# A change to a kernel

A Trainium2 kernel in Tile. Each change is traced through the code before it is run; then its result is given, and at the end why.

## The inputs

From the reference program:

~~~python
kernel_name = 'mk_decoder_postln_d1_seqx_r8_986c12'
~~~

The reference program's inputs, by name, type and shape:

~~~text
x: float32 [8, 128, 512]
ctx_4096: float32 [8, 128, 512]
mask_BxSxS2_ff0: float32 [8, 128, 128]
L0_attn_w_qkv: float32 [1536, 512]
L0_attn_b_qkv: float32 [1536]
L0_attn_w_out: float32 [512, 512]
L0_attn_b_out: float32 [512]
L0_xattn_wq: float32 [512, 4096]
L0_xattn_wk: float32 [512, 1024]
L0_xattn_wv: float32 [512, 1024]
L0_xattn_wo: float32 [4096, 512]
L0_ffn_gate_w: float32 [512, 8]
L0_ffn_up_w: float32 [512, 1024]
L0_ffn_down_w: float32 [1024, 512]
L0_ffn_fc1_w: float32 [512, 256]
L0_ffn_fc2_w: float32 [256, 512]
L0_ffn_expert_w: float32 [256, 256]
L0_ffn_ln_gamma: float32 [512]
L0_ffn_ln_beta: float32 [512]
~~~

## The kernel

This version passes the check below.

~~~python
from contextlib import ExitStack
import numpy as np
import concourse.bass as bass
import concourse.tile as tile
from concourse import mybir
from concourse._compat import with_exitstack
F32 = mybir.dt.float32
F32R = mybir.dt.float32r
BF16 = mybir.dt.bfloat16
AF = mybir.ActivationFunctionType
ALU = mybir.AluOpType
PSUM = bass.MemoryType.PSUM
DRAM = bass.MemoryType.DRAM
P = 128
B, S, D = 8, 128, 512
NT = B * S
KC = D // P
NH, HD = 32, 16
NG, GH = 8, 4
EPS = 1e-5
def bc(ap, axis, n):
    v = ap.unsqueeze(axis)
    shape = list(v.shape)
    shape[axis] = n
    return v.broadcast_to(shape)
@with_exitstack
def decoder_layer(ctx: ExitStack, tc: tile.TileContext, a, out):
    nc = tc.nc
    const = ctx.enter_context(tc.tile_pool(name="const", bufs=1))
    stage = ctx.enter_context(tc.tile_pool(name="stage", bufs=4))
    act = ctx.enter_context(tc.tile_pool(name="act", bufs=4))
    tok = ctx.enter_context(tc.tile_pool(name="tok", bufs=9))
    small = ctx.enter_context(tc.tile_pool(name="small", bufs=4))
    dram = ctx.enter_context(tc.tile_pool(name="scratch", bufs=1, space=DRAM))
    ps = ctx.enter_context(tc.tile_pool(name="ps", bufs=1, space=PSUM))
    nc.scalar.preload_act_table_set("natural_log_exp_and_others")
    eps = const.tile([P, 1], F32, name="eps")
    nc.vector.memset(eps, EPS)
    def col(name, src, n):
        t = const.tile([P, n], F32, name=name)
        nc.sync.dma_start(out=t, in_=src)
        return t
    def row(pool, name, src):
        t = pool.tile([P, D], F32, name=name)
        nc.sync.dma_start(out=t, in_=src.partition_broadcast(P))
        return t
    def f(t):
        return t.bitcast(F32)
    def split(src, hi, lo, lo_eng=None):
        nc.scalar.copy(hi, src)
        (lo_eng or nc.vector).tensor_tensor(lo, src, f(hi), ALU.subtract)
    def load_split(src, hi, lo, lo_eng=None, shape=None):
        shape = list(shape or src.shape)
        r = stage.tile([P, 512], F32, tag="raw", name="raw")
        n = 1
        for s in shape[1:]:
            n *= s
        v = r[:, :n]
        if len(shape) == 3:
            v = v.rearrange("p (a b) -> p a b", a=shape[1])
        nc.sync.dma_start(out=v, in_=src)
        split(v, hi, lo, lo_eng or nc.gpsimd)
    def mm3(po, pairs):
        n = len(pairs)
        for i, ((wh, wl), (xh, xl)) in enumerate(pairs):
            nc.tensor.matmul(po, wh, xh, start=i == 0, stop=False)
            nc.tensor.matmul(po, wh, xl, start=False, stop=False)
            nc.tensor.matmul(po, wl, xh, start=False, stop=i == n - 1)
    def psum(tag, bufs, n=512):
        return ps.tile([P, n], F32, tag=tag, bufs=bufs, name=f"ps_{tag}")
    def feature_major(src, pool, tag, bufs, halves, hf):
        hi = pool.tile([P, KC, 512], F32R, tag=tag, bufs=bufs, name="xT_h")
        lo = pool.tile([P, KC, 512], F32R, tag=tag, bufs=bufs, name="xT_l")
        for kc in range(KC):
            load_split(
                src[kc * P : (kc + 1) * P, hf * 512 : (hf + 1) * 512],
                hi[:, kc, :],
                lo[:, kc, :],
                nc.vector,
            )
        halves.append((hi, lo))
    def rstd_of(mv, name):
        v = mv[:, 1:2]
        r = small.tile([P, 1], F32, tag="rs0", name=f"{name}_r0")
        nc.scalar.activation(r, v, AF.Ln, bias=eps)
        nc.scalar.activation(r, r, AF.Exp, scale=-0.5)
        ve = small.tile([P, 1], F32, tag="rs1", name=f"{name}_ve")
        nc.vector.tensor_scalar(ve, v, EPS, -0.5, ALU.add, ALU.mult)
        t = small.tile([P, 1], F32, tag="rs2", name=f"{name}_t")
        nc.vector.tensor_scalar(t, r, r, ve, ALU.mult, ALU.mult)
        o = small.tile([P, 1], F32, tag="rs3", name=f"{name}_r")
        nc.vector.tensor_scalar(o, t, 1.5, r, ALU.add, ALU.mult)
        return o
    def moments(src, name):
        st = small.tile([P, 6], F32, tag="bst", name=f"{name}_st")
        nc.vector.bn_stats(st, src)
        mv = small.tile([P, 2], F32, tag="bmv", name=f"{name}_mv")
        nc.vector.bn_aggr(mv, st)
        return mv[:, 0:1], rstd_of(mv, name)
    def layernorm(dst, src, name):
        mean, r = moments(src, name)
        nc.vector.tensor_scalar(dst, src, mean, r, ALU.subtract, ALU.mult)
    def transpose4(src, tag, bufs):
        pt = psum(tag, bufs)
        for c in range(4):
            nc.tensor.transpose(pt[:, c * P : (c + 1) * P], src[:, c * P : (c + 1) * P], ident)
        return pt.rearrange("p (c n) -> p c n", c=4)
    def transpose_split(src, hi, lo, tag, bufs):
        split(transpose4(src, tag, bufs), hi, lo)
    zero = const.tile([P, 256], BF16, name="zero")
    nc.vector.memset(zero, 0.0)
    pz = psum("w", 1)
    for _ in range(14):
        nc.tensor.matmul(pz[:, 0:256], zero[:, 0:P], zero, start=True, stop=True)
    kscr = dram.tile([NG, 2, P, 512], F32, name="kscr")
    vscr = dram.tile([B, S, NG * P], F32, name="vscr")
    qscr = dram.tile([4, 2, 2, P, 512], F32, name="qscr")
    sscr = dram.tile([4, 2, 2, P, 512], F32, name="sscr")
    def rope(sw, pq, cos, sin, dst):
        nc.scalar.copy(sw[0:64, :], pq[64:128, :])
        nc.scalar.copy(sw[64:128, :], pq[0:64, :])
        v = lambda x: x.rearrange("p (b n) -> p b n", b=4)
        nc.vector.tensor_tensor(v(dst), v(pq), bc(cos, 1, 4), ALU.mult)
        nc.gpsimd.tensor_tensor(v(sw), v(sw), bc(sin, 1, 4), ALU.mult)
        nc.vector.tensor_tensor(dst, dst, sw, ALU.add)
    saw = tc.alloc_tile_pool(name="saw", bufs=1, side="right")
    ce = tc.alloc_tile_pool(name="ce", bufs=1)
    with tc.tile_pool(name="kv", bufs=1) as kv:
        cT, WK, WV = [], [], []
        def load_wk(g):
            wh = kv.tile([P, KC, P], F32R, tag="wk", bufs=16, name="wk_h")
            wl = kv.tile([P, KC, P], F32R, tag="wk", bufs=16, name="wk_l")
            load_split(a["wk"][:, g * P : (g + 1) * P].rearrange("(kc p) n -> p kc n", p=P), wh, wl, nc.vector)
            WK.append((wh, wl))
        def load_wv(c):
            wh = kv.tile([P, KC, 512], F32R, tag="wv", bufs=4, name="wv_h")
            wl = kv.tile([P, KC, 512], F32R, tag="wv", bufs=4, name="wv_l")
            for kc in range(KC):
                load_split(a["wv"][kc * P : (kc + 1) * P, c * 512 : (c + 1) * 512],
                           wh[:, kc, :], wl[:, kc, :], nc.vector)
            WV.append((wh, wl))
        def k_unit(hf, g):
            wh, wl = WK[g]
            pk = psum("a", 2)
            mm3(pk, [((wh[:, kc, :], wl[:, kc, :]), (cT[hf][0][:, kc, :], cT[hf][1][:, kc, :])) for kc in range(KC)])
            t = kv.tile([P, 512], F32, tag="rope_t", bufs=2, name="rope_t")
            rope(kv.tile([P, 512], F32, tag="rope_s", bufs=2, name="rope_s"), pk, cos_k, sin_k, t)
            nc.sync.dma_start(out=kscr[g, hf], in_=t)
        def v_unit(b, c):
            wh, wl = WV[c]
            xh, xl = cT[b // 4]
            sl = slice((b % 4) * P, (b % 4 + 1) * P)
            pv = psum("a", 2)
            mm3(pv, [((xh[:, kc, sl], xl[:, kc, sl]), (wh[:, kc, :], wl[:, kc, :])) for kc in range(KC)])
            vs = kv.tile([P, 512], F32, tag="vs", bufs=3, name="vs")
            nc.scalar.copy(vs, pv)
            nc.sync.dma_start(out=vscr[b, :, c * 512 : (c + 1) * 512], in_=vs)
        load_wk(0)
        feature_major(a["ctxT"], kv, "ctx", 4, cT, 0)
        load_wk(1)
        cos_k = col("cos_k", a["c_cos_k"], S)
        sin_k = col("sin_k", a["c_sin_k"], S)
        load_wv(0)
        for g in range(2, 5):
            load_wk(g)
        load_wv(1)
        for g in range(5, NG):
            load_wk(g)
        feature_major(a["ctxT"], kv, "ctx", 4, cT, 1)
        k_unit(0, 0)
        for g in range(1, NG):
            k_unit(0, g)
            v_unit((g - 1) % 4, (g - 1) // 4)
        k_unit(1, 0)
        v_unit(3, 1)
        for g in range(1, NG):
            k_unit(1, g)
            v_unit(4 + (g - 1) % 4, (g - 1) // 4)
        v_unit(7, 1)
    cos_q = col("cos_q", a["c_cos_q"], S)
    sin_q = col("sin_q", a["c_sin_q"], S)
    ident = col("ident", a["c_ident"], P)
    x1T = []
    x1 = []
    sd = tc.alloc_tile_pool(name="sd", bufs=1, side="right", reuse_waits="tile")
    sa = tc.alloc_tile_pool(name="sa", bufs=1, reuse_waits="tile")
    xT = []
    wv_h = saw.tile([P, KC, 512], F32R, tag="wbig", bufs=2, name="wv_h")
    wv_l = saw.tile([P, KC, 512], F32R, tag="wbig", bufs=2, name="wv_l")
    for kc in range(KC):
        load_split(a["wqkvT"][kc * P : (kc + 1) * P, 2 * D : 3 * D], wv_h[:, kc, :], wv_l[:, kc, :])
    feature_major(a["xT"], act, "act", 4, xT, 0)
    feature_major(a["xT"], act, "act", 4, xT, 1)
    bq = col("bqk", a["b_qkv"][0 : 2 * D].rearrange("(t p) -> p t", p=P), 8)
    bv = row(saw, "bv", a["b_qkv"][2 * D : 3 * D])
    bo = row(sd, "bo", a["b_out"])
    W = {}
    def load_wqk(t):
        W[t] = []
        for j in range(2):
            wh = saw.tile([P, KC, P], F32R, tag="wqk", bufs=4, name="wqk_h")
            wl = saw.tile([P, KC, P], F32R, tag="wqk", bufs=4, name="wqk_l")
            c0 = j * D + t * P
            load_split(a["wqkvT"][:, c0 : c0 + P].rearrange("(kc p) n -> p kc n", p=P), wh, wl)
            W[t].append((wh, wl))
    load_wqk(0)
    NK = 2
    kS = []
    for i in range(NK):
        t = sa.tile([96, 16, 2 * S], F32R, name=f"kS{i}")
        nc.gpsimd.memset(f(t), 0.0)
        kS.append(t)
    def qk_unit(t, hf, j):
        wh, wl = W[t][j]
        pq = psum("a", 2)
        mm3(pq, [((wh[:, kc, :], wl[:, kc, :]), (xT[hf][0][:, kc, :], xT[hf][1][:, kc, :])) for kc in range(KC)])
        h = sa.tile([P, 512], F32R, tag="qk", bufs=4, name="qk_h")
        l = sa.tile([P, 512], F32R, tag="qk", bufs=4, name="qk_l")
        bcol = bq[:, j * 4 + t : j * 4 + t + 1]
        nc.scalar.activation(h, pq, AF.Identity, bias=bcol)
        nc.vector.scalar_tensor_tensor(l, pq, bcol, f(h), ALU.add, ALU.subtract)
        for z, x in enumerate((h, l)):
            nc.sync.dma_start(out=(sscr if j else qscr)[t, hf, z], in_=f(x))
    for j in range(2):
        qk_unit(0, 0, j)
    VW = 32
    V = sa.tile([P, B, NH * 18 + VW - 18], F32, name="V")
    nc.gpsimd.memset(V, 1.0)
    for b in range(B):
        xh, xl = xT[b // 4]
        sl = slice((b % 4) * P, (b % 4 + 1) * P)
        pv = psum("a", 2)
        mm3(pv, [((xh[:, kc, sl], xl[:, kc, sl]), (wv_h[:, kc, :], wv_l[:, kc, :])) for kc in range(KC)])
        v3 = lambda x: x.rearrange("p (h d) -> p h d", h=NH)
        nc.vector.tensor_tensor(v3(V[:, b, 0 : NH * 18])[:, :, 0:16], v3(pv), v3(bv), ALU.add)
    for j in range(2):
        qk_unit(0, 1, j)
    O = [tok.tile([P, D], F32, tag="tok", name="O") for _ in range(B)]
    units = [(t, b) for t in range(4) for b in range(B)]
    AL, QS, KS, PR, PT, OT, OS = {}, {}, {}, {}, {}, {}, {}
    AO = psum("o", 1)
    def load_stack(k):
        t, hf = k // 2, k % 2
        if hf == 0:
            AL[t] = sa.tile([P, 8, S], F32, tag="alibi", bufs=2, name="alibi")
            nc.sync.dma_start(out=AL[t], in_=a["c_alibi"][:, t * 8 : (t + 1) * 8, :])
        qs = sa.tile([96, 4, 512], F32R, tag="qs", bufs=2, name="qs")
        for blk, z in enumerate((0, 0, 1)):
            nc.sync.dma_start(
                out=f(qs)[blk * 32 : blk * 32 + 32],
                in_=qscr[t, hf, z].rearrange("(r j) n -> r j n", j=4))
        QS[t, hf] = qs
        ks = kS[k % NK]
        for blk, z in enumerate((0, 1, 0)):
            for s in range(2):
                p0 = blk * 32 + s * 16
                nc.sync.dma_start(
                    out=f(ks)[p0 : p0 + 16, :, s * S : (s + 1) * S],
                    in_=sscr[t, hf, z, s * 64 : s * 64 + 64].rearrange("(d j) (b n) -> d (j b) n", j=4, b=4))
        KS[t, hf] = ks
    def sA(n):
        t, b = units[n]
        qs, ks, al = QS[t, b // 4], KS[t, b // 4], AL[t]
        nm = small.tile([P, 8], F32, tag="nm", name="nm")
        ns = sa.tile([P, 8, S], F32, tag="ns", bufs=2, name="ns")
        for jj in range(2):
            pS = psum("s", 2)
            for j in range(2):
                nc.tensor.matmul(
                    pS[:, j * 256 : j * 256 + 256], qs[:, jj * 2 + j, (b % 4) * S : (b % 4 + 1) * S],
                    ks[:, (jj * 2 + j) * 4 + b % 4, :], start=True, stop=True)
            for h4 in range(4):
                h = jj * 4 + h4
                nc.vector.tensor_tensor_reduce(
                    ns[:, h, :], pS[:, h4 * S : (h4 + 1) * S], al[:, h, :],
                    -0.25, 3.0e38, ALU.add, ALU.min, nm[:, h : h + 1])
            hs = slice(jj * 4, jj * 4 + 4)
            nc.gpsimd.tensor_tensor(ns[:, hs, :], ns[:, hs, :], bc(nm[:, hs], 2, S), ALU.subtract)
            nc.scalar.activation(ns[:, hs, :], ns[:, hs, :], AF.Exp, scale=-1.0)
        PR[n] = ns
    def sB(n):
        pT = sa.tile([P, 8, S], F32, tag="pT", bufs=2, name="pT")
        for j in range(2):
            sl = slice(j * 4, j * 4 + 4)
            nc.scalar.copy(pT[:, sl, :], transpose4(PR[n][:, sl, :].rearrange("p h n -> p (h n)"), "t", 2))
        PT[n] = pT
    def sC(n):
        t, b = units[n]
        pO = AO[:, 0:256]
        for z in range(2):
            for j in range(4):
                h = z * 4 + j
                c0 = (t * 8 + h) * 18
                nc.tensor.matmul(pO[32 * j : 32 * j + 32, z * S : z * S + S], V[:, b, c0 : c0 + VW], PT[n][:, h, :],
                                 start=True, stop=True)
        oS = sa.tile([P, 256], F32, tag="oS", bufs=2, name="oS")
        nc.scalar.copy(oS, pO)
        OS[n] = oS
    def sE(n):
        t, b = units[n]
        pT = AO[:, 256:512]
        for z in range(2):
            nc.tensor.transpose(pT[:, z * S : z * S + S], OS[n][:, z * S : z * S + S], ident)
        o3 = pT.rearrange("p (h d) -> p h d", d=32)
        rc = small.tile([P, 8], F32, tag="rc", name="rc")
        nc.vector.reciprocal(rc, o3[:, :, 16])
        nc.vector.tensor_tensor(
            O[b][:, t * P : (t + 1) * P].rearrange("p (h d) -> p h d", d=16), o3[:, :, 0:16], bc(rc, 2, 16), ALU.mult)
    WOUT = []
    def load_wout():
        wh = saw.tile([P, KC, 512], F32R, tag="wbig", bufs=2, name="wout_h")
        wl = saw.tile([P, KC, 512], F32R, tag="wbig", bufs=2, name="wout_l")
        for kc in range(KC):
            load_split(a["woutT"][kc * P : (kc + 1) * P, :], wh[:, kc, :], wl[:, kc, :])
        WOUT.extend((wh, wl))
    RES = {}
    def sD0(b):
        res = sd.tile([P, D], F32, tag="res", bufs=2, name="res")
        nc.sync.dma_start(out=res, in_=a["x"][b])
        nc.gpsimd.tensor_tensor(res, res, bo, ALU.add)
        RES[b] = res
    def sD1(b):
        if b % 4 == 0:
            x1T.append((act.tile([P, KC, 512], F32R, tag="act", bufs=4, name="x1T_h"),
                        act.tile([P, KC, 512], F32R, tag="act", bufs=4, name="x1T_l")))
        oh = sd.tile([P, KC, P], F32R, tag="oth", bufs=1, name="oT_h")
        ol = sd.tile([P, KC, P], F32R, tag="otl", bufs=1, name="oT_l")
        transpose_split(O[b], oh, ol, "w", 1)
        OT[b] = oh, ol
    def sD2(b):
        oh, ol = OT[b]
        wh, wl = WOUT
        res = RES[b]
        po = psum("a", 2)
        mm3(po, [((oh[:, kc, :], ol[:, kc, :]), (wh[:, kc, :], wl[:, kc, :])) for kc in range(KC)])
        nc.vector.tensor_tensor(res, po, res, ALU.add)
        xb = tok.tile([P, D], F32, tag="tok", name="x1")
        layernorm(xb, res, "ln1")
        x1.append(xb)
    def sD3(b):
        sl = slice((b % 4) * P, (b % 4 + 1) * P)
        transpose_split(x1[b], x1T[b // 4][0][:, :, sl], x1T[b // 4][1][:, :, sl], "w", 1)
    NU = len(units)
    for k in range(NK):
        load_stack(k)
    def drain(n):
        if 0 <= n - 30 < B:
            sD3(n - 30)
        if 0 <= n - 28 < B:
            sD2(n - 28)
        if 0 <= n - 27 < B:
            sD1(n - 27)
        if 0 <= n - 26 < B:
            sD0(n - 26)
    NUC = NG * B
    POOLS = {"ce": ce}
    KINDS = {
        "wq0": ("ce", 4), "wq1": ("ca", 4), "k": ("ca", 3), "v": ("ca", 6), "ns": ("ca", 3), "pt": ("ca", 4),
        "ot": ("ca", 4), "rope_s": ("ca", 2), "q": ("ca", 10), "wo0": ("ca", 8), "fy": ("ca", 4), "fz": ("ca", 2),
        "wo1": ("cb", 8), "fx": ("cb", 10),
    }
    def ct(kind, name, shape=(P, 512), dtype=F32R):
        pool, n = KINDS[kind]
        return POOLS[pool].tile(list(shape), dtype, tag=kind, bufs=n, name=name)
    WQ = {}
    flip = [0]
    def lo_engine():
        flip[0] += 1
        return nc.vector if flip[0] % 2 and flip[0] < 24 else nc.gpsimd
    def load_wq(g, h):
        kind = "wq0" if h < 2 else "wq1"
        wh, wl = ct(kind, "wq_h", (P, KC, P)), ct(kind, "wq_l", (P, KC, P))
        c0 = (g * GH + h) * P
        load_split(a["wq"][:, c0 : c0 + P].rearrange("(kc p) n -> p kc n", p=P), wh, wl, lo_engine())
        WQ[g, h] = wh, wl
    for n in range(-1, NU + 2):
        if 0 <= n < NU:
            sB(n)
        if n + 1 < NU:
            sA(n + 1)
            t, b = units[n + 1]
            if b == 0 and t < 3:
                load_wqk(t + 1)
            if b == 0 and t == 2:
                load_wout()
            k = t * 2 + b // 4 + NK
            if b % 4 == 3 and k < 8:
                load_stack(k)
        if 0 <= n - 1 < NU:
            sC(n - 1)
        if 0 <= n - 2 < NU:
            sE(n - 2)
        if 0 <= n < NU:
            t, b = units[n]
            if t < 3 and b < 4:
                qk_unit(t + 1, b // 2, b % 2)
        drain(n)
        if n in (20, 22):
            load_wq(0, (n - 20) // 2)
    sa.release()
    ca = tc.alloc_tile_pool(name="ca", bufs=1, reuse_waits="tile")
    POOLS["ca"] = ca
    WO, Q, KV = {}, {}, {}
    CP, CT, CO = {}, {}, {}
    def load_wo(g, h):
        kind = f"wo{g % 2}"
        wh, wl = ct(kind, "wo_h"), ct(kind, "wo_l")
        r0 = (g * GH + h) * P
        load_split(a["wo"][r0 : r0 + P, :], wh, wl, lo_engine())
        WO[g, h] = wh, wl
    def load_kv(u):
        g, hf = u // 2, u % 2
        k = ct("k", "k", (P, 512), F32)
        nc.sync.dma_start(out=k, in_=kscr[g, hf])
        vh = ct("v", "v_h", (P, 4, P), F32R)
        vl = ct("v", "v_l", (P, 4, P), F32R)
        load_split(vscr[hf * 4 : hf * 4 + 4, :, g * P : (g + 1) * P].rearrange("b k n -> k b n"), vh, vl)
        KV[u] = k, vh, vl
    def loads(k):
        if not 0 <= k < NUC:
            return
        u, h = k // 4, k % 4
        if u % 2 == 0:
            load_wq(u // 2, h)
            load_wo(u // 2, h)
        if h == 0:
            load_kv(u)
    def q_unit(k):
        if not 0 <= k < NUC:
            return
        u, h = k // 4, k % 4
        g, hf = u // 2, u % 2
        wh, wl = WQ[g, h]
        pq = psum("a", 2)
        mm3(pq, [((wh[:, kc, :], wl[:, kc, :]), (x1T[hf][0][:, kc, :], x1T[hf][1][:, kc, :])) for kc in range(KC)])
        Q[u, h] = ct("q", "q", dtype=F32)
        rope(ct("rope_s", "rope_s", dtype=F32), pq, cos_q, sin_q, Q[u, h])
    def cA(n):
        if not 0 <= n < NUC:
            return
        u, i = n // 4, n % 4
        b = (u % 2) * 4 + i
        k = KV[u][0]
        sl = slice(i * S, (i + 1) * S)
        mask = ca.tile([P, S], F32, tag="mask", bufs=2, name="mask")
        nc.sync.dma_start(out=mask, in_=a["mask"][b])
        nm = small.tile([P, GH], F32, tag="cnm", name="cnm")
        sm = small.tile([P, GH], F32, tag="csm", name="csm")
        ns = ct("ns", "ns", (P, GH, S), F32)
        pS = psum("s", 2)
        for h in range(GH):
            o = pS[:, h * S : (h + 1) * S]
            nc.tensor.matmul(o, Q[u, h][:, sl], k[:, sl], start=True, stop=True)
            nc.vector.tensor_tensor_reduce(
                ns[:, h, :], o, mask, -1.0, 3.0e38, ALU.add, ALU.min, nm[:, h : h + 1])
        for h in range(GH):
            nc.scalar.activation(ns[:, h, :], ns[:, h, :], AF.Exp, bias=nm[:, h : h + 1], scale=-1.0,
                                 accum_out=sm[:, h : h + 1])
        rc = small.tile([P, GH], F32, tag="crc", name="crc")
        nc.vector.reciprocal(rc, sm)
        nc.vector.tensor_tensor(ns, ns, bc(rc, 2, S), ALU.mult)
        CP[n] = ns
    def cB(n):
        if not 0 <= n < NUC:
            return
        pth = ct("pt", "pt_h", (P, GH, S), F32R)
        ptl = ct("pt", "pt_l", (P, GH, S), F32R)
        transpose_split(CP[n].rearrange("p h n -> p (h n)"), pth, ptl, "t", 2)
        CT[n] = pth, ptl
    def cC(n):
        if not 0 <= n < NUC:
            return
        u, i = n // 4, n % 4
        _, vh, vl = KV[u]
        pth, ptl = CT[n]
        pO = psum("o", 1)
        fl = lambda x: x.rearrange("p h n -> p (h n)")
        mm3(pO, [((vh[:, i, :], vl[:, i, :]), (fl(pth), fl(ptl)))])
        oh = ct("ot", "ot_h", (P, GH, S), F32R)
        ol = ct("ot", "ot_l", (P, GH, S), F32R)
        split(pO, fl(oh), fl(ol))
        CO[n] = oh, ol
    def cD(n):
        if not 0 <= n < NUC:
            return
        u, i = n // 4, n % 4
        b = (u % 2) * 4 + i
        oh, ol = CO[n]
        pw = psum("w", 1)
        mm3(pw, [((oh[:, h, :], ol[:, h, :]), WO[u // 2, h]) for h in range(GH)])
        nc.vector.tensor_tensor(x1[b], pw, x1[b], ALU.add)
    LA, LW = 6, 9
    def pair(kind, name, src, shape=(P, 512)):
        h, l = ct(kind, f"{name}_h", shape), ct(kind, f"{name}_l", shape)
        load_split(src, h, l)
        return h, l
    cols = lambda x, m: x[:, m * P : (m + 1) * P].rearrange("(kc p) n -> p kc n", p=P)
    F1, UP, DN, EF, EX, F2, AFF = [], [], [], [], [], [], []
    def ef_unit():
        eh, el = EX[0]
        for m in range(2):
            pe = psum("a", 2)
            sl = slice(m * P, (m + 1) * P)
            mm3(pe, [((eh[:, kc, sl], el[:, kc, sl]), F2[kc]) for kc in range(2)])
            h, l = ct("fx", "ef_h"), ct("fx", "ef_l")
            split(pe, h, l)
            EF.append((h, l))
    def up_load(m):
        UP.append(pair(("wq0", "wq1", "q", "q")[m // 2], "up", cols(a["up"], m), (P, KC, P)))
    def dn_load(k):
        DN.append(pair(f"wo{k // 4}", "dn", a["down"][k * P : (k + 1) * P, :]))
    def f1_load(m):
        rows = slice(m * 256, (m + 1) * 256)
        fh, fl = ct("fx", "f1_h", (P, 2, 272)), ct("fx", "f1_l", (P, 2, 256))
        load_split(a["fc1"][rows, :].rearrange("(kc p) n -> p kc n", p=P), fh[:, :, 0:256], fl)
        load_split(a["gate"][rows, :].rearrange("(kc p) n -> p kc n", p=P), fh[:, :, 256:264], fh[:, :, 264:272])
        F1.append((fh, fl))
    jobs = {
        42: [lambda: EX.append(pair("fx", "ex", a["expT"].rearrange("(kc p) n -> p kc n", p=P), (P, 2, 256)))],
        43: [lambda: F2.append(pair("fx", "f2", a["fc2"][0:P, :]))],
        44: [lambda: F2.append(pair("fx", "f2", a["fc2"][P : 2 * P, :]))],
        45: [ef_unit],
        47: [lambda: f1_load(0)],
        48: [lambda: f1_load(1)],
    }
    for m in range(4):
        jobs[51 + m] = [lambda m=m: up_load(m)]
        jobs[59 + m] = [lambda m=m: up_load(4 + m), lambda m=m: dn_load(m)]
    x2T = []
    def ln2(b):
        layernorm(x1[b], x1[b], "ln2")
        if b % 4 == 0:
            x2T.append((act.tile([P, KC, 512], F32R, tag="act", bufs=4, name="x2T_h"),
                        act.tile([P, KC, 512], F32R, tag="act", bufs=4, name="x2T_l")))
        sl = slice((b % 4) * P, (b % 4 + 1) * P)
        transpose_split(x1[b], x2T[b // 4][0][:, :, sl], x2T[b // 4][1][:, :, sl], "t", 2)
    load_wq(0, 2)
    load_kv(0)
    load_wq(0, 3)
    for n in range(NU + 2, NU + 7):
        drain(n)
        if n < NU + 6:
            q_unit(n - NU - 2)
    for h in range(2):
        load_wo(0, h)
    sd.release()
    saw.release()
    POOLS["cb"] = tc.alloc_tile_pool(name="cb", bufs=1, reuse_waits="tile")
    for h in range(2, 4):
        load_wo(0, h)
    for k in range(4, LW - 2):
        loads(k)
    for n in range(-2, NUC + 2):
        loads(n + LW)
        cA(n + 1)
        cB(n)
        cD(n - 1)
        cC(n)
        q_unit(n + LA)
        for job in jobs.get(n, []):
            job()
        if n - 2 >= NUC - 8:
            ln2(n - 2 - (NUC - 8))
    for k in range(4, 8):
        dn_load(k)
    gam = ct("fx", "gam", dtype=F32)
    nc.sync.dma_start(out=gam, in_=a["gamma"].partition_broadcast(P))
    bet = ct("fx", "bet", dtype=F32)
    nc.sync.dma_start(out=bet, in_=a["beta"].partition_broadcast(P))
    htags = ["v"] * 6 + ["pt"] * 4 + ["ot"] * 4 + ["k"] * 2
    def up_unit(hf, m):
        xh, xl = x2T[hf]
        wh, wl = UP[m]
        pu = psum("a", 2)
        mm3(pu, [((wh[:, kc, :], wl[:, kc, :]), (xh[:, kc, :], xl[:, kc, :])) for kc in range(KC)])
        r = ct("ns", "relu", (P, 512), F32)
        nc.scalar.activation(r, pu, AF.Relu)
        nc.gpsimd.tensor_tensor(r, r, r, ALU.mult)
        th, tl = htags[2 * m], htags[2 * m + 1]
        hh, hl = ct(th, "h_h"), ct(tl, "h_l")
        split(r, hh, hl)
        return hh, hl
    def lat_unit(hf, i, L):
        xh, xl = x2T[hf]
        sl = slice(i * P, (i + 1) * P)
        pl = psum("o", 1)
        for kc in range(KC):
            fh, fl = F1[kc // 2]
            j = kc % 2
            nc.tensor.matmul(pl[:, 0:272], xh[:, kc, sl], fh[:, j, :], start=kc == 0, stop=False)
            nc.tensor.matmul(pl[:, 0:264], xl[:, kc, sl], fh[:, j, 0:264], start=False, stop=False)
            nc.tensor.matmul(pl[:, 0:256], xh[:, kc, sl], fl[:, j, :], start=False, stop=kc == KC - 1)
        lg = small.tile([P, 8], F32, tag="lg", name="lg")
        nc.scalar.copy(lg, pl[:, 264:272])
        nc.vector.tensor_tensor(lg, pl[:, 256:264], lg, ALU.add)
        top = small.tile([P, 8], F32, tag="top", name="top")
        nc.vector.max(top, lg)
        rs = small.tile([P, 1], F32, tag="rsum", name="rsum")
        nc.vector.tensor_tensor(rs, top[:, 0:1], top[:, 1:2], ALU.add)
        lt = ct("fz", "lat", (P, 256), F32)
        nc.scalar.activation(lt, pl[:, 0:256], AF.Copy, scale=rs)
        pt = psum("t", 2)
        for kc in range(2):
            nc.tensor.transpose(pt[:, kc * P : (kc + 1) * P], lt[:, kc * P : (kc + 1) * P], ident)
        for kc in range(2):
            split(pt[:, kc * P : (kc + 1) * P], L[kc][0][:, sl], L[kc][1][:, sl])
    def out_unit(hf, i, H, L):
        b = hf * 4 + i
        sl = slice(i * P, (i + 1) * P)
        nc.gpsimd.tensor_tensor(x1[b], x1[b], bet, ALU.add)
        pd = psum("s", 2)
        mm3(pd, [((h[:, sl], l[:, sl]), w) for (h, l), w in zip(L + H, EF + DN)])
        mean, r = moments(pd, "ln3")
        z = ct("q", "z", dtype=F32)
        nc.vector.scalar_tensor_tensor(z, pd, mean, gam, ALU.subtract, ALU.mult)
        nc.vector.scalar_tensor_tensor(z, z, r, x1[b], ALU.mult, ALU.add)
        y = ct("rope_s", "y", (P, 512), F32)
        layernorm(y, z, "ln4")
        nc.sync.dma_start(out=out[b], in_=y)
    for hf in range(2):
        L = [(ct("fy", "lat_h"), ct("fy", "lat_l")) for _ in range(2)]
        for i in range(4):
            lat_unit(hf, i, L)
        H = [up_unit(hf, m) for m in range(8)]
        for i in range(4):
            out_unit(hf, i, H, L)
    for pool in (POOLS["cb"], ca, ce):
        pool.release()
def _consts():
    c = {}
    c["c_ident"] = np.eye(P, dtype=np.float32)
    inv = (np.float32(1.0) / np.float32(10000.0) ** (np.arange(0, P, 2, dtype=np.float32) / np.float32(P))).astype(np.float32)
    ang = np.arange(S, dtype=np.float32)[:, None] * inv[None, :]
    cos = np.concatenate([np.cos(ang), np.cos(ang)], -1).T.astype(np.float32)
    sin = np.concatenate([-np.sin(ang), np.sin(ang)], -1).T.astype(np.float32)
    sc = np.float32(1.0 / np.sqrt(np.float64(P)))
    c["c_cos_k"] = np.ascontiguousarray(cos)
    c["c_sin_k"] = np.ascontiguousarray(sin)
    c["c_cos_q"] = np.ascontiguousarray(cos * sc)
    c["c_sin_q"] = np.ascontiguousarray(sin * sc)
    m = np.arange(1, NH + 1, dtype=np.float32) * np.float32(8.0 / NH)
    slopes = (1.0 / np.power(2.0, m.astype(np.float64))).astype(np.float32)
    pos = np.arange(1 - S, 1, dtype=np.float32)
    al = (slopes[:, None] * pos[None, :]).astype(np.float32) * np.float32(4.0)
    causal = np.arange(S)[:, None] >= np.arange(S)[None, :]
    c["c_alibi"] = np.ascontiguousarray(
        np.where(causal[:, None, :], al[None, :, :], np.float32(-4.0e9)).astype(np.float32))
    return c
def kernel(x, ctx_4096, mask_BxSxS2_ff0, L0_attn_w_qkv, L0_attn_b_qkv, L0_attn_w_out, L0_attn_b_out,
           L0_xattn_wq, L0_xattn_wk, L0_xattn_wv, L0_xattn_wo, L0_ffn_gate_w, L0_ffn_up_w, L0_ffn_down_w,
           L0_ffn_fc1_w, L0_ffn_fc2_w, L0_ffn_expert_w, L0_ffn_ln_gamma, L0_ffn_ln_beta):
    import concourse.bacc as _bacc
    from concourse.bass_utils import run_bass_kernel_spmd as _run
    t = lambda v: np.ascontiguousarray(np.asarray(v).T)
    n = lambda v: np.ascontiguousarray(np.asarray(v))
    head = lambda r: r.reshape(4, 4, 2, HD).transpose(0, 2, 3, 1).reshape(-1)
    rows = np.arange(3 * D)
    order = np.concatenate([head(rows[:D]), head(rows[D : 2 * D]), rows[2 * D :]])
    arrays = {
        "x": n(x),
        "xT": t(np.asarray(x).reshape(NT, D)),
        "ctxT": t(np.asarray(ctx_4096).reshape(NT, D)),
        "mask": n(mask_BxSxS2_ff0),
        "wqkvT": t(np.asarray(L0_attn_w_qkv)[order]),
        "b_qkv": n(np.asarray(L0_attn_b_qkv)[order]),
        "woutT": t(L0_attn_w_out),
        "b_out": n(L0_attn_b_out),
        "wq": n(L0_xattn_wq),
        "wk": n(L0_xattn_wk),
        "wv": n(L0_xattn_wv),
        "wo": n(L0_xattn_wo),
        "gate": n(L0_ffn_gate_w),
        "up": n(L0_ffn_up_w),
        "down": n(L0_ffn_down_w),
        "fc1": n(L0_ffn_fc1_w),
        "fc2": n(L0_ffn_fc2_w),
        "expT": t(L0_ffn_expert_w),
        "gamma": n(L0_ffn_ln_gamma),
        "beta": n(L0_ffn_ln_beta),
    }
    arrays.update(_consts())
    nc = _bacc.Bacc("TRN2", target_bir_lowering=False, num_devices=1)
    feed, args = {}, {}
    for name, v in arrays.items():
        feed[f"in_{name}"] = v
        args[name] = nc.dram_tensor(f"in_{name}", v.shape, mybir.dt.from_np(v.dtype), kind="ExternalInput").ap()
    o = nc.dram_tensor("out_0", (B, S, D), F32, kind="ExternalOutput").ap()
    with tile.TileContext(nc, schedule_with_timeline_sim=True) as tc:
        decoder_layer(tc, args, o)
    r = _run(nc, [feed], core_ids=[0])
    return r.results[0]["out_0"]
~~~

## The check

Each version is built for the chip and then run in the instruction-level simulator with its race detector on. The run must end, and the outputs must be finite and agree with the reference within bounds. A version can fail by a data race, a semaphore race, a deadlock, NaN or inf, wrong values, a read of memory that it has not written, or a refusal by the build. The simulator fills memory that was never written with NaN and refuses most reads of bytes that still belong to an earlier tile. Tile gives a tile its slot at its first write; tiles of one tag take their slots in the order in which the code first writes them, while other ready work may be reordered; a deadlock over slots is found when the kernel is built. The race detector takes semaphore waits and drains, with what follows from them, as order. Queue order serves between TensorE's matmuls and transposes, except in the row-tile case below; on another engine it does not order a compute instruction's write after an earlier compute instruction's read, whatever the distance. It also counts as data races, when nothing orders them, two engines on one PSUM bank and 32-partition quadrant, reads included; two matmuls from different row tiles of one tiling mode into one bank and quadrant; and two Pool instructions in which different Q7 cores both read or both write the same 16 partitions, the cores being counted from each operand's start partition. A wait on an engine's compute instruction covers its earlier compute instructions. Most reads of SBUF or PSUM bytes last written under another tensor's name are refused, padding included.

## Change 1, to the kernel above

~~~diff
--- before.py
+++ after.py
@@ -226,7 +226,7 @@
     VW = 32
     V = sa.tile([P, B, NH * 18 + VW - 18], F32, name="V")
     nc.gpsimd.memset(V, 1.0)
-    for b in range(B):
+    def vs_unit(b):
         xh, xl = xT[b // 4]
         sl = slice((b % 4) * P, (b % 4 + 1) * P)
         pv = psum("a", 2)
@@ -235,15 +235,15 @@
         nc.vector.tensor_tensor(v3(V[:, b, 0 : NH * 18])[:, :, 0:16], v3(pv), v3(bv), ALU.add)
     for j in range(2):
         qk_unit(0, 1, j)
+    for b in range(4):
+        vs_unit(b)
     O = [tok.tile([P, D], F32, tag="tok", name="O") for _ in range(B)]
-    units = [(t, b) for t in range(4) for b in range(B)]
+    units = [(t, hf * 4 + i) for hf in range(2) for t in range(4) for i in range(4)]
     AL, QS, KS, PR, PT, OT, OS = {}, {}, {}, {}, {}, {}, {}
-    AO = psum("o", 1)
     def load_stack(k):
-        t, hf = k // 2, k % 2
-        if hf == 0:
-            AL[t] = sa.tile([P, 8, S], F32, tag="alibi", bufs=2, name="alibi")
-            nc.sync.dma_start(out=AL[t], in_=a["c_alibi"][:, t * 8 : (t + 1) * 8, :])
+        t, hf = k % 4, k // 4
+        AL[t, hf] = sa.tile([P, 8, S], F32, tag="alibi", bufs=2, name="alibi")
+        nc.sync.dma_start(out=AL[t, hf], in_=a["c_alibi"][:, t * 8 : (t + 1) * 8, :])
         qs = sa.tile([96, 4, 512], F32R, tag="qs", bufs=2, name="qs")
         for blk, z in enumerate((0, 0, 1)):
             nc.sync.dma_start(
@@ -260,7 +260,7 @@
         KS[t, hf] = ks
     def sA(n):
         t, b = units[n]
-        qs, ks, al = QS[t, b // 4], KS[t, b // 4], AL[t]
+        qs, ks, al = QS[t, b // 4], KS[t, b // 4], AL[t, b // 4]
         nm = small.tile([P, 8], F32, tag="nm", name="nm")
         ns = sa.tile([P, 8, S], F32, tag="ns", bufs=2, name="ns")
         for jj in range(2):
@@ -286,7 +286,7 @@
         PT[n] = pT
     def sC(n):
         t, b = units[n]
-        pO = AO[:, 0:256]
+        pO = psum("o", 1)[:, 0:256]
         for z in range(2):
             for j in range(4):
                 h = z * 4 + j
@@ -298,7 +298,7 @@
         OS[n] = oS
     def sE(n):
         t, b = units[n]
-        pT = AO[:, 256:512]
+        pT = psum("w", 1)[:, 0:256]
         for z in range(2):
             nc.tensor.transpose(pT[:, z * S : z * S + S], OS[n][:, z * S : z * S + S], ident)
         o3 = pT.rearrange("p (h d) -> p h d", d=32)
@@ -339,19 +339,13 @@
         x1.append(xb)
     def sD3(b):
         sl = slice((b % 4) * P, (b % 4 + 1) * P)
-        transpose_split(x1[b], x1T[b // 4][0][:, :, sl], x1T[b // 4][1][:, :, sl], "w", 1)
+        transpose_split(x1[b], x1T[b // 4][0][:, :, sl], x1T[b // 4][1][:, :, sl], "a", 2)
     NU = len(units)
-    for k in range(NK):
-        load_stack(k)
-    def drain(n):
-        if 0 <= n - 30 < B:
-            sD3(n - 30)
-        if 0 <= n - 28 < B:
-            sD2(n - 28)
-        if 0 <= n - 27 < B:
-            sD1(n - 27)
-        if 0 <= n - 26 < B:
-            sD0(n - 26)
+    load_stack(0)
+    def drain(n, d, lags=None):
+        for lag, step in lags or ((4, sD3), (2, sD2), (1, sD1), (0, sD0)):
+            if n - lag in d:
+                step(d[n - lag])
     NUC = NG * B
     POOLS = {"ce": ce}
     KINDS = {
@@ -373,30 +367,33 @@
         c0 = (g * GH + h) * P
         load_split(a["wq"][:, c0 : c0 + P].rearrange("(kc p) n -> p kc n", p=P), wh, wl, lo_engine())
         WQ[g, h] = wh, wl
+    D0 = {21 + 3 * b: b for b in range(4)}
     for n in range(-1, NU + 2):
+        if n + 1 < NU:
+            sA(n + 1)
         if 0 <= n < NU:
             sB(n)
         if n + 1 < NU:
-            sA(n + 1)
-            t, b = units[n + 1]
-            if b == 0 and t < 3:
-                load_wqk(t + 1)
-            if b == 0 and t == 2:
+            m, i = (n + 1) // 4, (n + 1) % 4
+            if i == 0 and m < 3:
+                load_wqk(m + 1)
+            if n + 1 == 14:
                 load_wout()
-            k = t * 2 + b // 4 + NK
-            if b % 4 == 3 and k < 8:
-                load_stack(k)
         if 0 <= n - 1 < NU:
             sC(n - 1)
         if 0 <= n - 2 < NU:
             sE(n - 2)
         if 0 <= n < NU:
-            t, b = units[n]
-            if t < 3 and b < 4:
-                qk_unit(t + 1, b // 2, b % 2)
-        drain(n)
-        if n in (20, 22):
-            load_wq(0, (n - 20) // 2)
+            m, i = n // 4, n % 4
+            if m < 3:
+                qk_unit(m + 1, i // 2, i % 2)
+            if m == 3:
+                vs_unit(4 + i)
+            if i == 1 and m < 7:
+                load_stack(m + 1)
+        drain(n, D0)
+        if n in (28, 30):
+            load_wq(0, (n - 28) // 2)
     sa.release()
     ca = tc.alloc_tile_pool(name="ca", bufs=1, reuse_waits="tile")
     POOLS["ca"] = ca
@@ -489,7 +486,7 @@
         pw = psum("w", 1)
         mm3(pw, [((oh[:, h, :], ol[:, h, :]), WO[u // 2, h]) for h in range(GH)])
         nc.vector.tensor_tensor(x1[b], pw, x1[b], ALU.add)
-    LA, LW = 6, 9
+    LA, LW = 6, 8
     def pair(kind, name, src, shape=(P, 512)):
         h, l = ct(kind, f"{name}_h", shape), ct(kind, f"{name}_l", shape)
         load_split(src, h, l)
@@ -537,10 +534,11 @@
     load_wq(0, 2)
     load_kv(0)
     load_wq(0, 3)
-    for n in range(NU + 2, NU + 7):
-        drain(n)
-        if n < NU + 6:
-            q_unit(n - NU - 2)
+    D1 = {b: 4 + b for b in range(4)}
+    for n in range(9):
+        drain(n, D1, ((5, sD3), (3, sD2), (1, sD1), (0, sD0)))
+        if 0 <= n - 0 < 4:
+            q_unit(n - 0)
     for h in range(2):
         load_wo(0, h)
     sd.release()
~~~

### Trace

1. Hunks in order.
- H1: the self-attention V loop becomes `vs_unit(b)`; touches `V`, PSUM tag "a", `xT`, `wv_h/wv_l` (tag "wbig", 2 slots).
- H2: `vs_unit` for b=0..3 up front; `units` becomes half-major; `AO` removed; `load_stack(k)` maps `t, hf = k % 4, k // 4`; one alibi tile per stack.
- H3: `sA` indexes `AL[t, b // 4]`.
- H4: `sC` takes a new "o" tile; H5: `sE` takes a new "w" tile.
- H6: `sD3` moves to tag "a"; only `load_stack(0)` up front; `drain` is driven by a dict.
- H7: main loop rescheduled: `sA` before `sB`, `load_wout` at n=13, `vs_unit(4+i)` at n=12..15, `load_stack(m+1)` at i==1, `D0`, `load_wq` at n=28, 30.
- H8: `LW` 9 to 8.
- H9: tail drain with `D1`, `q_unit(0..3)`.

2. Stack supply. Unit n has m=n//4, t=m%4, hf=m//4, so stack k=m serves units 4m..4m+3. `qk_unit(m + 1, i // 2, i % 2)` writes half 0 (q, then k) at n=4m and 4m+1, and `load_stack(m + 1)` follows in trip 4m+1. The first reader `sA(4m+4)` is at n=4m+3. Stack 4 (t=0, hf=1) comes from `qk_unit(0, 1, j)` before the loop; stacks 5..7 come from n=2,3; 6,7; 10,11. `kS[(m+1) % 2]` was last read by `sA(4m-1)` at n=4m-2, earlier in the code. The "qs" and "alibi" tags hold stacks m and m+1 in 2 slots. Every stack is written before it is read.

3. Tag "wqk", 4 slots. `load_wqk(1)` at n=-1 needs W[0] released; its last readers `qk_unit(0, 1, j)` precede the loop. `load_wqk(2)` at n=3 is traced before `qk_unit(1, 1, 1)` of the same trip, which still reads W[1]. The passing version had finished with W[t] before the load. Does this close a cycle? `qk_unit(1,1,1)` needs a "qk" slot (freed by sync DMAs of earlier units) and an "a" slot; neither needs W[2]. The stalled writes hold "raw" slots, but `qk_unit` takes no raw tile. With ready work reorderable, the scheduler can run it first. No cycle is forced here.

4. Tag "wbig", 2 slots. `load_wout()` at n+1==14, n=13, allocates `wout_h`, `wout_l`, whose slots are held by `wv_h`, `wv_l`. Their readers now include `vs_unit(4)` (n=12), `vs_unit(5)` (n=13, later in the trip), `vs_unit(6)` (n=14), `vs_unit(7)` (n=15). So the first write `nc.scalar.copy(hi, src)` waits for `vs_unit(7)`. What does `vs_unit(7)` need? `psum("a", 2)`, `xT[1]`, `bv`, and a VectorE add into `V`. Tag "a" order: qk units up to n=11, vs 4, 5, 6, 7; none depends on `wout`. The four `load_split` calls take all 4 "raw" slots and stall, but the next raw user is `load_wq` at n=28, and `load_stack` DMAs directly. The add into `V[:, 7]` conflicts with no wout reader. First reader of `WOUT` is `sD2(0)` at n=23. The wait resolves if the scheduler defers the split, which the slot-at-first-write rule allows.

5. V reads. `sC(n-1)` reads `V[:, b, c0:c0+32]`. b=4 first appears in unit 16, `sC(16)` at n=17, after `vs_unit(7)` at n=15. Padding columns come from `memset(V, 1.0)`.

6. `D0 = {21:0, 24:1, 27:2, 30:3}`; n runs to 33.
- sD0: n=21, 24, 27, 30. sD1: 22, 25, 28, 31. sD2: 23, 26, 29, 32. sD3: 25, 28, 31, and 34.
- n=34 is outside `range(-1, NU + 2)`, whose last value is 33. `sD3(3)` is not called here.
- O[0..3] are complete after `sE(12..15)` at n=14..17, before sD1.

7. Tail: `D1 = {0:4, 1:5, 2:6, 3:7}`, n=0..8. sD3 at n-5 in 0..3 gives b=4..7 at n=5..8; sD2 at n=3..6; sD1 at n=1..4; sD0 at n=0..3. `sD3(3)` is not called here either. So `x1T[0][0][:, :, 384:512]` and the lo tile's same columns are never written. `q_unit(0)`, u=0, hf=0, reads `x1T[0][0][:, kc, :]`, all 512 columns. The slot is an "act" slot earlier held by `xT`, so the bytes in columns 384:512 still belong to that tile. That is a refused read at run time, on every schedule, unless the build fails first.

8. Build-time slot cycles that could come first. Tag "res", 2 slots: the tail order is sD0(4) n=0, sD0(5) n=1, sD0(6) n=2, sD0(7) n=3, with sD2(4) at n=3. `res6` waits for sD2(4), which needs `OT[4]`. Tags "oth"/"otl", 1 slot: sD1(4) n=1, sD1(5) n=2 waits for sD2(4) to release `oh4`. sD1(5) holds the "w" bank meanwhile; sD2(4) needs "a", not "w". "a" order: q_unit(0), q_unit(1), q_unit(2), sD2(4), q_unit(3), sD2(5), sD3(4), and so on.

9. Do q_unit(0..2) release "a" without sD2(4)? They need WQ[0,0..2], and "q" and "rope_s" in pool `ca`. `ca` is allocated after `sa.release()`, whose users end with sC/sE of unit 31. `load_wq(0,2)`, `load_kv(0)`, `load_wq(0,3)` write "wq1" (4 slots) and "v", all free. `rope` reads `pq` and frees it. So sD2(4) gets "a". It also needs a "tok" slot: 9 slots, O[0..3], O[4..7] first written at n=18..21, x1[0] takes the ninth, x1[1] takes O[0]'s, and x1[4] takes O[3]'s, freed at sD1(3). x1[5] needs O[4], freed by sD1(4). The chain then runs: sD2(4) frees oh4, sD1(5) proceeds, frees "w" and O[5], sD2(5) proceeds.

10. Tag "act", 4 slots. x1T[0] is first written at `sD3(0)`, n=25; `xT` was last read by `vs_unit(7)` at n=15. x1T[1] takes the other two slots. Free in time.

11. PSUM count: w1, a2, s2, t2, o1 = 8 banks, unchanged. `sE` and `sD1` alternate on "w" in code order: sE(n-2) then sD1 in one trip; sD1's split needs `oh`, freed by sD2 of the previous batch two trips earlier. In `sC` all matmuls use `start=True` to one tile, read by one ScalarE copy; `sE`'s tile is read by VectorE only.

12. `LW = 8`. `range(4, LW - 2)` gives loads(4), loads(5); the loop begins `loads(-2 + 8)` = loads(6). No gap. `q_unit(n + 6)` for k=8 at n=2 needs WQ[1,0], loaded by loads(8) at n=0. `jobs` at n=51..54 reuse "wq0"/"wq1" after the last loads (k=59 at n=51): `up_load(0)` takes wq0 behind WQ[7,0], WQ[7,1], read for the last time by q_unit(60), (61) at n=54, 55; it defers, one step different from before but with no reader until the FFN. `WO` loads come one trip later, which eases slots.

13. Weighing. The deferred writes of steps 3, 4 and 8 could turn into a build deadlock only if the scheduler mishandles them; no forced cycle was found. The missing `sD3(3)` is certain: 30+4=34 exceeds the last trip 33, and `D1` covers only b=4..7. The expected first failure is the matmul in `q_unit(0)` reading columns 384:512 of `x1T[0]`, bytes still belonging to `xT`.

Verdict before the run: it reads memory that it has not written, or goes out of bounds (chance of passing: 2 in 100).

### Result

The version read memory that it had not written, or went out of bounds.

~~~text
RuntimeError: Attempt to read data for sbuf tensor x1T_h_2627 (id: 332) accessed memory that's potentially conflicting with
  - xT_l_856 (line 73, id: 116)
~~~

## Trying a fix

Step 7 found it: `x1T_h_2627` is the hi tile of `x1T[0]`, columns 384:512 unwritten, over bytes of `xT_l_856`. `D0`, ending at 30, puts `sD3(3)` at 34. A repair must call it before `q_unit(0)`; one more trip does so without moving other steps.

~~~diff
--- before.py
+++ after.py
@@ -369,5 +369,5 @@
         WQ[g, h] = wh, wl
     D0 = {21 + 3 * b: b for b in range(4)}
-    for n in range(-1, NU + 2):
+    for n in range(-1, NU + 3):
         if n + 1 < NU:
             sA(n + 1)
~~~

Trip 34 passes no guard except `34 - 4 in D0`, so it adds only `sD3(3)`, which fills the last 128 columns of both tiles ahead of `q_unit(0)`. It takes one more "a" tile, released by its split, and no new SBUF. The failing version already passed the slot check. What remains is a race or a slot cycle in the new schedule, or a fault after `q_unit(0)` that the refused read hid. Chance of passing: 88 in 100.

The patched version passed the check.

The run confirms that with `sD3(3)` called in trip 34 the whole kernel builds, ends and agrees with the reference; the patched version was not run on a chip. The patch cures the fault, since the missing columns are now written before `q_unit(0)`. It gives up no part of the change. Another place to mend is the tail: by the code, an entry `-5: 3` in `D1` would call only `sD3(3)`, in tail trip 0 ahead of `q_unit(0)` (not run).

## Why change 1 failed

The rule is the check's: most reads of SBUF or PSUM bytes last written under another tensor's name are refused, and the matmul's read in `q_unit(0)` is one of them. Before the change the main loop and the tail called one `drain(n)` over consecutive n, so no batch could fall between them, and `sD3(3)` came at n = 33, ahead of `q_unit(0)` at 34. By the code, a chip would silently project stale `xT` values as batch 3's cross-attention queries (not run).

The trace in hindsight. Steps 6 and 7 decided it, and they hold.

Step 12's "one step different from before" does not hold for the wait. `LA` and `jobs` are unchanged, so `up_load(0)` at n = 51 stood behind `q_unit(60)` at n = 54 before the change as well; only the loads moved by one trip.

Steps 3, 4, 8 and 12 rested on the scheduler deferring stalled writes. The failing version was built and simulated, so no slot deadlock arose there, and the patched version was built too. It also ran the code after the refused read, and no second fault showed.

To carry over. When pipeline stages are driven by a start table plus lags, add the largest start to the largest lag and compare the sum with the last trip of the loop. Then list every (stage, batch) call to confirm that each slice of a tile is written before any read that covers it, whether its slot is reused or fresh.
